# A change to a kernel

A Trainium2 kernel in raw Bass. Each change is traced through the code before it is run; then its result is given, and at the end why.

## The inputs

From the reference program:

~~~python
kernel_name = 'mk_seq_postln_d1_jaxref_r4_6ea376'
~~~

The reference program's inputs, by name, type and shape:

~~~text
L0_attn_x: float32 [1, 4096, 256]
L0_attn_Wqkv_w: float32 [256, 256]
L0_attn_Wqkv_b: float32 [256]
L0_attn_U: float32 [16, 32]
L0_attn_Wo_w: float32 [256, 256]
L0_ffn_w1_w: float32 [1024, 256]
L0_ffn_w1_s: float32 [1024]
L0_ffn_w2_w: float32 [1024, 256]
L0_ffn_w2_s: float32 [1024]
L0_ffn_h1_w: float32 [1024, 1024]
L0_ffn_h1_s: float32 [1024]
L0_ffn_h2_w: float32 [1024, 1024]
L0_ffn_h2_s: float32 [1024]
L0_ffn_w3_w: float32 [256, 1024]
L0_ffn_w3_s: float32 [256]
~~~

## The kernel

This version passes the check below. Parts that the changes do not touch are left out, as marked.

~~~python
# ... lines 1 to 3 stand in the diff
from concourse import mybir
F32, F32R, BF16, I32 = mybir.dt.float32, mybir.dt.float32r, mybir.dt.bfloat16, mybir.dt.int32
ALU = mybir.AluOpType
ACT = mybir.ActivationFunctionType
AX = mybir.AxisListType
P = 128
N, D, H = 4096, 256, 16
DK = D // H
HALF = DK // 2
NT = N // P
QW = 512
NQ = N // QW
TQ = QW // P
HT = NT // H
KT = N // P
DC = D // P
HID = 1024
HC = HID // P
VW = 32
BL = 4
NBLK = H // BL
KQ = 8
KEYS = KQ * P
QPB = KT // KQ
PAIRS = 2 * KT
NB_ALL = NQ * NBLK
SLOTS = 3
RING = 6
ROUND = 1.5 * 2.0 ** 23
# ... lines 33 to 35 left out
WCHUNKS = (2 * DC * HID + 2 * HC * HID + HC * D) // QW
SUM_LOW, SUM_HIGH = 1e-26, 1e37
SHIFT = 0.04
WPIECES = [2 * DC * HID // QW, HC * HID // QW, HC * HID // QW, HC * D // QW]
XT, PR, KT_, KG, KN, KM, QT_, QN = "XT", "PR", "KT", "KG", "KN", "KM", "QT", "QN"
# ... lines 41 to 43 left out
SETUP_AT = {}
for _g, _xt, _pr, _kt, _kg, _kn, _km in ((2, 0, 0, 1, 3, 7, 0), (3, 9, 10, 16, 18, 22, 24), (4, 23, 25, 34, 36, 40, 0),
                                         (5, 41, 42, 48, 50, 54, 56), (6, 55, 57, 66, 68, 72, 0),
                                         (7, 73, 74, 80, 82, 86, 88)):
    for _u, *_v in ((_xt, XT, 0, _g), (_pr, PR, 0, _g), (_pr + 1, PR, 1, _g), (_kt, KT_, 0, _g), (_kt + 1, KT_, 1, _g),
                    (_kg, KG, 0, _g), (_kg + 1, KG, 1, _g), (_kn, KN, 0, _g), (_km, KM, 0, _g)):
        if tuple(_v) not in BEFORE and (_v[0] != KM or _g % 2):
            assert _u not in SETUP_AT
            SETUP_AT[_u] = tuple(_v)
for _g in range(1, NQ):
    _u = 88 + 10 * _g
    SETUP_AT.update({_u: (QT_, 0, _g), _u + 1: (QT_, 1, _g), _u + 5: (QN, 0, _g)})
AFTER = {(PR, 1, 0): [("keys", 0), ("quantise", 1), ("queries", 0)], (QN, 0, 0): [("quantise", 2)], (KM, 0, NQ - 1): [("queries", 1)]}
for _g in range(1, NQ):
    AFTER[PR, 1, _g] = [("keys", _g)]
    if 2 <= _g < NQ - 1:
        AFTER[KG, 1, _g] = [("quantise", _g + 1)]
    if _g < NQ - 1:
# ... lines 62 to 68 stand in the diff
        self.eng, self.sem, self.base, self.n = eng, sem, base, 0
    def did(self, ins):
        ins.then_inc(self.sem, 1)
        self.n += 1
    def settle(self):
        self.eng.wait_ge(self.sem, self.base + self.n)
def postln_block(nc, a, out):
    ctx = ExitStack()
    with ctx:
        def sb(name, shape, dt):
            return ctx.enter_context(nc.sbuf_tensor(name, shape, dt))
        def sem(name):
            return ctx.enter_context(nc.semaphore(name))
        KSD = nc.dram_tensor("KSD", (H, 2 * DK + 1, N), F32).ap()
        QSD = nc.dram_tensor("QSD", (H, 2 * DK + 2, N), F32).ap()
        ident = sb("ident", [P, P], F32)
        identb = sb("identb", [P, P], BF16)
        sgn = sb("sgn", [P, 2, DC, D], BF16)
# ... lines 87 to 97 left out
        same = sb("same", [P, QW], F32)
        flag = sb("flag", [1, 2], I32)
        epsc = sb("epsc", [P, 1], F32)
        def scope(*shapes):
            with ExitStack() as life:
                return [life.enter_context(nc.sbuf_tensor(*shape)) for shape in shapes]
        def weight_tiles(life, exact):
            dt, tag = (F32R, "r") if exact else (F32, "f")
            return [life.enter_context(nc.sbuf_tensor(name + tag, shape, dt)) for name, shape in (
                ("w12", [P, 2, DC, HID]), ("wh1", [P, HC, HID]), ("wh2", [P, HC, HID]), ("w3", [P, HC, D]))]
        def mlp_memory(exact, weights):
            dt, tag, parts = (F32R, "r", 2) if exact else (F32, "f", 1)
            xb, yb, qb2, SL, hf, a, b, x1 = scope(
                ("xb" + tag, [P, XB * TQ, D], F32),
                ("yb" + tag, [P, TQ * D], F32),
                ("qb2" + tag, [P, TQ, D], BF16),
                ("SL" + tag, [P, 2, QW], F32),
                ("hf" + tag, [P, FB, QW], F32),
                ("hidden_a" + tag, [P, parts, HC, QW], dt),
                ("hidden_b" + tag, [P, parts, HC, QW], dt), ("x1T" + tag, [P, parts, DC, QW], dt))
            w12, h1, h2, w3 = weights
# ... lines 119 to 124 stand in the diff
                ("KSL", [P, 2, 2, KEYS], F32R),
                ("QSL", [P, 2, 2, QW], F32R),
                ("V17", [P, NT, H, DK + 1], F32),
                ("accS", [P, QW], F32),
                ("Y", [P, YS, H, DK], F32),
                ("LS", [P, NB_ALL, H], F32),
                ("rl", [P, H], F32))
            mlp[True] = mlp_memory(True, weights)
            MK, MQ, mrow = scope(("MK", [P, N], F32R), ("MQ", [P, N], F32R), ("mrow", [P, 2, P], F32R))
        with ExitStack() as life:
            mlp[False] = mlp_memory(False, weight_tiles(life, False))
        (TD, TP, xg, xq, qb, rq, rk, rkT, sqq, sqk, qhl, khl, sqr, kcr, rotq, rotk, bias, UTt, gblk, ones, nbk,
         kmp) = scope(
            ("TD", [P, 4 * QW], F32), ("TP", [P, 4 * QW], F32),
            ("xg", [P, 2, TQ, D], F32), ("xq", [P, TQ, D], F32), ("qb", [P, TQ, D], BF16),
            ("rq", [P, TQ, H, DK], F32), ("rk", [P, TQ, H, DK], F32), ("rkT", [P, 2, QW], F32),
            ("sqq", [P, 2, QW], F32R), ("sqk", [P, 2, QW], F32R),
            ("qhl", [P, 2, 2, QW], F32R), ("khl", [P, 2, 2, QW], F32R),
            ("sqr", [H, QW], F32R), ("kcr", [H, KEYS], F32R),
# ... lines 144 to 146 left out
        PS = ctx.enter_context(nc.psum_tensor("PS", [P, 8, QW], F32))
        ACC, MISC = PS[:, 6, :], PS[:, 7, :]
        MISCB = MISC.bitcast(BF16).rearrange("p (a b) -> p a b", b=P)
        W = TD[:, 0:1024].rearrange("p (w c d) -> p w c d", w=2, d=D)
        WA = TD[:, 1024:2048].rearrange("p (w c d) -> p w c d", w=2, d=D)
        WB = TP[:, 0:1024].rearrange("p (w c d) -> p w c d", w=2, d=D)
        WSG = TP[:, 1024:1536].bitcast(BF16).rearrange("p (w c d) -> p w c d", w=2, d=D)
        wc = [yq[:, :, :].rearrange("p i d -> p (i d)")[:, k * QW:(k + 1) * QW] for k in range(2)]
        wc16 = [qTb[:, 4 * k:4 * k + 4, :].rearrange("p a b -> p (a b)") for k in range(2)]
        consts_in, weights_in, x_in = sem("consts_in"), sem("weights_in"), [sem(f"x_in{k}") for k in range(2)]
        dve_set, pe_set = sem("dve_set"), sem("pe_set")
        dve_p, dve_c = sem("dve_p"), sem("dve_c")
        x_used, q_ready, proj_saved, qT_saved = sem("x_used"), sem("q_ready"), sem("proj_saved"), sem("qT_saved")
        rq_ready, rk_ready, rk_saved = sem("rq_ready"), sem("rk_ready"), sem("rk_saved")
        setup_full, setup_read = sem("setup_full"), sem("setup_read")
        q_high, k_high, q_abs, k_abs = sem("q_high"), sem("k_high"), sem("q_abs"), sem("k_abs")
        consts_ready, dve_s = sem("consts_ready"), sem("dve_s")
        q_out, k_out = [sem(f"q_out{g}") for g in range(NQ)], [sem(f"k_out{g}") for g in range(NQ)]
        qn_out, consts_out = [sem(f"qn_out{g}") for g in range(NQ)], [sem(f"consts_out{b}") for b in range(NBLK)]
# ... lines 166 to 174 stand in the diff
            for name in ("k_in", "q_in", "y_out"):
                at[name] = [sem(f"{name}{k}_{tag}") for k in range(2)]
            at["rows"] = rows
            return at
        def wait_alone(eng, *waits):
            waits = [(sem, value if isinstance(value, int) else eng.to_reg(value)) for sem, value in waits]
            eng.wait_ge(consts_in, 16)
            for sem, value in waits:
                eng.wait_ge(sem, value)
        first, again = attempt("first", 3 * DK + 1), attempt("again", 3 * DK + 2)
        sums_checked, sums_T, flag_ready = sem("sums_checked"), sem("sums_T"), sem("flag_ready")
        m_in, m_done = sem("m_in"), sem("m_done")
        half_ready = [sem(f"half_ready{k}") for k in range(2)]
        half_used = [sem(f"half_used{k}") for k in range(2)]
        negmax_ready, negmaxT_ready, mrow_high, mrow_ready, mrow_out = (
            sem("negmax_ready"), sem("negmaxT_ready"), sem("mrow_high"), sem("mrow_ready"), sem("mrow_out"))
        final_ready = sem("final_ready")
        y_ready, yT_ready, yT_saved, o_ready = sem("y_ready"), sem("yT_ready"), sem("yT_saved"), sem("o_ready")
        var_ready, std_ready, x1_ready = sem("var_ready"), sem("std_ready"), sem("x1_ready")
        x1T_ready, x1T_saved = sem("x1T_ready"), sem("x1T_saved")
        l_ready = [sem(f"layer{k + 1}_ready") for k in range(4)]
        l_saved = [sem(f"layer{k + 1}_saved") for k in range(4)]
        l_read = [sem(f"layer{k + 1}_read") for k in range(3)]
        silu_saved, x1_split, dve_f = sem("silu_saved"), sem("x1_split"), sem("dve_f")
# ... lines 199 to 209 left out
        def keys_in(at, n0, q):
            b, k = divmod(q, QPB)
            if at is first:
                return b * 160 + (96 if k < 2 else 160)
            return n0 * (QPB * 32) + (q // 2 + 1) * 64
        def scores_pe(pe, at, n0, pair):
            unit, s = divmod(pair, 2)
            b, kt = divmod(unit, KT)
            q, k = divmod(b * KT + kt, KQ)
            if s == 0 and k == 0:
                pe.wait_ge(at["k_in"][q % 2], keys_in(at, n0, q))
            if s == 0 and kt == 0:
                pe.wait_ge(at["q_in"][b % 2], n0 * 32 + (b // 2 + 1) * 64)
            for e in range(2):
                r = slice(64 * e, 64 * e + at["rows"])
                ins = pe.matmul(PS[:, 2 * (pair % SLOTS) + e, :], KSL[r, q % 2, s, k * P:(k + 1) * P],
                                QSL[r, b % 2, s, :], start=True, stop=True, tile_position=(64 * e, 0))
            ins.then_inc(at["scores_ready"], 1)
        def sums_pe(pe, at, unit, hb):
            kt = unit % KT
            c, u = divmod(kt, HT)
            for i in range(BL):
                h = hb * BL + i
                ins = pe.matmul(ACC[i * VW:i * VW + DK + 1, :], V17[:, HT * h + u, c, :],
                                PB[:, (2 * unit + i // 2) % RING, (i % 2) * QW:(i % 2 + 1) * QW],
                                start=kt == 0, stop=kt == KT - 1, tile_position=(0, i * VW))
            ins.then_inc(at["probs_free"], 1)
        def attend_pe(pe, at, n0, blocks, one):
            units = blocks * KT
            for pair in range(SLOTS):
                scores_pe(pe, at, n0, pair)
            for unit in range(units):
                pe.wait_ge(at["probs_ready"], n0 * PAIRS + (2 * unit + 2 + one))
# ... lines 243 to 249 left out
        def attend_act(act, at, n0, blocks, one):
            for pair in range(2 * blocks * KT):
                act.wait_ge(at["scores_ready"], n0 * PAIRS + (pair + 1 + one))
                if pair >= RING or one:
                    act.wait_ge(at["probs_free"], n0 * KT + (max(0, (pair - RING) // 2 + 1) + one))
                slot = 2 * (pair % SLOTS)
                act.activation(PB[:, pair % RING, :], PS[:, slot:slot + 2, :].rearrange("p a b -> p (a b)"),
                               ACT.Exp).then_inc(at["probs_ready"], 1)
        def attend_dve(v, at, n0, blocks, one):
            sums = accS[:, :].rearrange("p (b f) -> p b f", f=VW)
            for b in range(blocks):
                s = Steps(v, at["dve_step"], n0 * 2 + (2 * b + 2 * one))
                v.wait_ge(at["probs_free"], n0 * KT + (b * KT + KT + one))
                if b > 0 or one:
                    v.wait_ge(at["y_ready"], n0 + (b + one))
                v.transpose(accS[:, :], ACC).then_inc(at["acc_saved"], 1)
# ... lines 266 to 271 left out
                v.tensor_tensor(Y[:, b % YS, :, :], sums[:, :, 0:DK], rl[:, :].unsqueeze(2).to_broadcast([P, H, DK]),
                                ALU.mult).then_inc(at["y_ready"], 1)
        y_rows = a["y"].rearrange("(n r) (q c) -> n (r q) c", n=NB_ALL, c=H * DK)
        def load_keys(sp, at, q):
            hb, k = divmod(q % (NBLK * QPB), QPB)
            ks = KSD.rearrange("(s e) r k -> e r s k", e=2)
            for e in range(2):
                for r0, r1, to in ((0, 2 * DK, 0), (DK, 2 * DK, 2 * DK)):
                    sp.dma_start(KSL[64 * e + to:64 * e + to + r1 - r0, q % 2, :, :].bitcast(F32),
                                 ks[e, r0:r1, 2 * hb:2 * hb + 2, k * KEYS:(k + 1) * KEYS]).then_inc(at["k_in"][q % 2], 16)
        def load_consts(sp, at, q):
            hb = q // QPB % NBLK
            ks = KSD.rearrange("(s e) r k -> e r s k", e=2)
            for e in range(2):
                sp.dma_start(KSL[64 * e + 3 * DK:64 * e + 3 * DK + 1, q % 2, :, :].bitcast(F32),
                             ks[e, 2 * DK:2 * DK + 1, 2 * hb:2 * hb + 2, 0:KEYS]).then_inc(at["k_in"][q % 2], 16)
        def load_queries(sp, at, b, j):
            hb = b % NBLK
            qs = QSD.rearrange("(s e) r k -> e r s k", e=2)
            for e in range(2):
                for r0, r1, to in ((0, DK, 0), (0, at["rows"] - DK, DK)):
                    sp.dma_start(QSL[64 * e + to:64 * e + to + r1 - r0, b % 2, :, :].bitcast(F32),
                                 qs[e, r0:r1, 2 * hb:2 * hb + 2, bass.ds(j * QW, QW)]).then_inc(at["q_in"][b % 2], 16)
        def attend_sp(sp, at, n0, j0, blocks, one):
# ... lines 296 to 304 left out
            if one:
                sp_wait(at["scores_ready"], n0 * PAIRS + one)
            load_queries(sp, at, 0, j0)
            for q in range(blocks * QPB):
                if q >= 2:
                    sp_wait(at["scores_ready"], n0 * PAIRS + ((q - 1) * 2 * KQ + one))
# ... lines 311 to 322 left out
        def setup_pe(pe, what, i, g):
# ... lines 324 to 339 left out
            elif what in (KT_, QT_):
                src, ready = (rk, rk_ready) if what == KT_ else (rq, rq_ready)
# ... lines 342 to 348 left out
            elif what in (KN, QN):
                src, ready = (sqk, k_abs) if what == KN else (sqq, q_abs)
# ... lines 351 to 357 left out
        def setup_act(act, what, i, g):
            use = USE[what, i, g]
            bank = PS[:, bank_number[use], :]
            if use < len(BEFORE) and what in (XT, KT_, KG, QT_):
                act.wait_ge(setup_full, use + 1)
                if what == XT:
                    if g:
                        act.wait_ge(setup_full, USE[PR, 1, g - 1] + 1)
                    act.copy(qTb[:, :, :].rearrange("p a b -> p (a b)"), bank.bitcast(BF16)).then_inc(qT_saved, 1)
                elif what == KT_:
                    if g:
                        act.wait_ge(setup_full, USE[KG, i, g - 1] + 1)
                    act.copy(rkT[:, i, :], bank).then_inc(rk_saved, 1)
                else:
                    hl, high, out, count = (khl, k_high, k_out, 128) if what == KG else (qhl, q_high, q_out, 64)
                    if i == 0 and g:
                        act.wait_ge(out[g - 1], count)
                    act.copy(hl[:, 0, i, :], bank).then_inc(high, 1)
            if what == KG and i == 1:
                act.wait_ge(k_high, 2 * g + 2)
                if g:
                    act.wait_ge(setup_full, USE[KN, 0, g - 1] + 1)
                act.activation(sqk[:, :, :], khl[:, 0, :, :].bitcast(F32), ACT.Abs).then_inc(k_abs, 1)
            if what == QT_ and i == 1:
                act.wait_ge(q_high, 2 * g + 2)
                if g:
                    act.wait_ge(setup_full, USE[QN, 0, g - 1] + 1)
                act.activation(sqq[:, :, :], qhl[:, 0, :, :].bitcast(F32), ACT.Abs).then_inc(q_abs, 1)
        def quantise(v, s, g):
# ... lines 387 to 396 left out
            if g:
                v.wait_ge(setup_full, USE[XT, 0, g - 1] + 1)
            v.tensor_scalar(qb[:, :, :], xq[:, :, :], ROUND, -ROUND, ALU.add, ALU.add).then_inc(q_ready, 1)
            v.wait_ge(q_ready, g + 1)
        def rotate_queries(v, s, g):
# ... lines 402 to 410 left out
            if g:
                v.wait_ge(setup_full, USE[QT_, 1, g - 1] + 1)
            v.tensor_tensor(rq[:, :, :, 0:HALF], t[0], t[1], ALU.subtract).then_inc(rq_ready, 1)
            v.tensor_tensor(rq[:, :, :, HALF:DK], t[2], t[3], ALU.add).then_inc(rq_ready, 1)
        def keys_of(x):
            return x.rearrange("p i c f -> p (i c) f").rearrange("p (h k) f -> p h k f", h=TQ // HT)
        def rotate_keys(v, s, g):
# ... lines 418 to 428 left out
            if g:
                v.wait_ge(setup_full, USE[KT_, 1, g - 1] + 1)
            v.tensor_tensor(rkv[:, :, :, 0:HALF], t[0], t[1], ALU.subtract).then_inc(rk_ready, 1)
            v.tensor_tensor(rkv[:, :, :, HALF:DK], t[2], t[3], ALU.add).then_inc(rk_ready, 1)
        def setup_dve(v, s, what, i, g):
# ... lines 434 to 436 left out
            if what == XT:
                if before:
                    v.wait_ge(qT_saved, g + 1)
                    v.nop().then_inc(setup_read, 1)
                else:
                    v.wait_ge(setup_full, use + 1)
                    if g:
                        v.wait_ge(setup_full, USE[PR, 1, g - 1] + 1)
                    v.tensor_copy(qTb[:, :, :].rearrange("p a b -> p (a b)"), bank.bitcast(BF16)).then_inc(qT_saved, 1)
                    v.wait_ge(qT_saved, g + 1)
                    v.nop().then_inc(setup_read, 1)
            elif what == PR:
                m = mx[:, g % 2, :, :]
                v.wait_ge(setup_full, use + 1)
                for k in range(2):
                    ins = v.scalar_tensor_tensor(xq[:, 2 * i + k, :], bank[:, k * D:(k + 1) * D],
                                                 m[:, 2, 2 * i + k:2 * i + k + 1], alpha[:, 0, :], ALU.mult, ALU.mult)
                ins.then_inc(setup_read, 1)
                if i == 1:
                    v.wait_ge(setup_read, use + 1)
                    v.tensor_tensor(V17[:, g * TQ:(g + 1) * TQ, :, 0:DK], xq[:, :, :].rearrange("p i (c f) -> p i c f", f=DK),
                                    bias[:, :].rearrange("p (c f) -> p c f", f=DK).unsqueeze(1).to_broadcast([P, TQ, H, DK]),
                                    ALU.add).then_inc(proj_saved, 1)
                    v.wait_ge(proj_saved, g + 1)
            elif what == KT_:
                if before:
                    v.wait_ge(rk_saved, 2 * g + i + 1)
                    v.nop().then_inc(setup_read, 1)
                else:
# ... lines 466 to 468 left out
                    v.nop().then_inc(setup_read, 1)
            elif what in (KG, QT_):
                hl, high, out, count = (khl, k_high, k_out, 128) if what == KG else (qhl, q_high, q_out, 64)
                v.wait_ge(setup_full, use + 1)
                if i == 0 and g:
                    v.wait_ge(out[g - 1], count)
                    v.wait_ge(k_abs if what == KG else q_abs, g)
# ... lines 476 to 478 left out
                v.tensor_tensor(hl[:, 1, i, :], bank, hl[:, 0, i, :].bitcast(F32), ALU.subtract).then_inc(setup_read, 1)
            elif what == QN:
# ... lines 481 to 483 left out
                v.tensor_copy(sqr[:, :], bank[0:H, :]).then_inc(setup_read, 1)
            elif what == KN:
                v.wait_ge(setup_full, use + 1)
                v.tensor_reduce(kmp[:, 2 * g:2 * g + 2], bank[0:H, :].rearrange("p (u k) -> p u k", u=2), AX.X,
                                ALU.max).then_inc(setup_read, 1)
            elif what == KM:
                v.wait_ge(setup_full, use + 1)
                v.tensor_reduce(kmp[:, H:H + 1], bank[0:H, 0:H], AX.X, ALU.max).then_inc(setup_read, 1)
                v.wait_ge(setup_read, use + 1)
                if g > 1:
                    v.wait_ge(consts_out[g // 2 - 1], 16)
                v.tensor_scalar(kcr[:, :], ones[0:H, :], kmp[:, H:H + 1], -SHIFT, ALU.mult, ALU.mult).then_inc(consts_ready, 1)
# ... lines 496 to 502 left out
        def store_setup(sp, what, i, g):
# ... lines 504 to 506 left out
            if what == KG and i == 1:
                sp.wait_ge(setup_read, USE[KG, 1, g] + 1)
# ... lines 509 to 512 left out
                                "f (c k) -> c f k", c=8), khl[:, p, half, u * 256:(u + 1) * 256].bitcast(F32)).then_inc(k_out[g], 16)
            if what == QT_ and i == 1:
                sp.wait_ge(setup_read, USE[QT_, 1, g] + 1)
                for p in range(2):
                    for half in range(2):
                        sp.dma_start(QSD[8 * half:8 * half + 8, p * DK:(p + 1) * DK, g * QW:(g + 1) * QW],
                                     qhl[:, p, half, :].bitcast(F32)).then_inc(q_out[g], 16)
            if what == QN:
                sp.wait_ge(setup_read, USE[QN, 0, g] + 1)
                sp.dma_start(QSD[:, 2 * DK:2 * DK + 1, g * QW:(g + 1) * QW].rearrange("h a k -> (h a) k"),
                             sqr[:, :].bitcast(F32)).then_inc(qn_out[g], 16)
            if what == KM:
                b = g // 2
                sp.wait_ge(consts_ready, b + 1)
                sp.dma_start(KSD[BL * b:BL * b + BL, 2 * DK:2 * DK + 1, 0:KEYS].rearrange("h a k -> (h a) k"),
                             kcr[BL * b:BL * b + BL, :].bitcast(F32)).then_inc(consts_out[b], 16)
# ... lines 529 to 571 stand in the diff
            v.wait_ge(at["acc_saved"], b + 2)
            s.did(v.reciprocal(rl[:, :], sums[:, :, DK]))
            s.did(v.tensor_copy(LS[:, b, :], sums[:, :, DK]))
            s.settle()
            if b >= YS:
# ... lines 577 to 582 stand in the diff
                    store_setup(sp, *SETUP_AT[unit - 1])
# ... lines 584 to 596 stand in the diff
                    if unit == CONSTS_AT[b]:
                        sp.wait_ge(consts_out[b], 16)
                        load_consts(sp, at, QPB * b)
                    if unit == CONSTS_AT[b] + 6:
                        load_consts(sp, at, QPB * b + 1)
                b = unit // KT
                if unit % KT == 17 and b + 1 < NB_ALL:
                    if (b + 1) % NBLK == 0:
                        sp.wait_ge(q_out[(b + 1) // NBLK], 64)
                        sp.wait_ge(qn_out[(b + 1) // NBLK], 16)
                    load_queries(sp, at, b + 1, (b + 1) // NBLK)
                if unit % KT == 3 and b > 0:
                    spill_first(sp, at, b - 1)
            spill_first(sp, at, NB_ALL - 1)
        def spill_first(sp, at, b):
# ... lines 612 to 630 left out
        def maxima_pe(pe):
            pe.nop().then_inc(m_done, 1)
            for k in range(2):
                pe.nop().then_inc(half_used[k], 1)
            with pe.Fori(0, H) as h:
# ... lines 636 to 645 left out
                pe.transpose(PS[0:NT, 0, 0:P], negmax, ident[:, :]).then_inc(negmaxT_ready, 1)
                pe.nop().then_inc(m_done, 1)
        def maxima_dve(v):
            v.nop().then_inc(mrow_ready, 1)
            v.nop().then_inc(mrow_out, 1)
            with v.Fori(0, H) as h:
# ... lines 652 to 660 left out
                v.tensor_copy(mrow[0:NT, 0, :], PS[0:NT, 0, 0:P]).then_inc(mrow_high, 1)
                v.wait_ge(mrow_high, h + 1)
                v.tensor_tensor(mrow[0:NT, 1, :], PS[0:NT, 0, 0:P], mrow[0:NT, 0, :].bitcast(F32),
                                ALU.subtract).then_inc(mrow_ready, 1)
# ... lines 665 to 675 left out
        def weight_piece(exact, n):
            w12, wh, w3 = mlp[exact][5:8]
            tiles = [w12[:, :, :, :].rearrange("p w c n -> p (w c n)"), wh[0][:, :, :].rearrange("p c n -> p (c n)"),
                     wh[1][:, :, :].rearrange("p c n -> p (c n)"), w3[:, :, :].rearrange("p c n -> p (c n)")]
            for k in range(4):
                if n < WPIECES[k]:
                    return tiles[k][:, n * QW:(n + 1) * QW], w_in[exact][k]
                n -= WPIECES[k]
        def feed_pool(pool, exact):
            if not exact:
                for k in range(4):
                    pool.wait_ge(w_in[True][k], w_count[True][k])
                w12, wh, w3 = mlp[exact][5:8]
                n12, nh = 2 * DC * HID, HC * HID
                for w, dst, at, n in ((0, w12[:, :, :, :].rearrange("p w c n -> p (w c n)"), 0, n12),
# ... lines 691 to 693 left out
                    pool.dma_start(dst, a["mlp"][:, at:at + n]).then_inc(w_in[exact][w], 16)
            for k in range(4):
                pool.wait_ge(w_in[exact][k], w_count[exact][k])
        def feed_sp(sp, exact):
# ... lines 698 to 706 left out
            def load_x(g):
                k = g % XB * TQ
                for s in range(4):
                    sp.dma_start(xb[s * VW:(s + 1) * VW, k:k + TQ, :], x_v[g, s]).then_inc(x_back, 16)
# ... lines 711 to 715 left out
            for g in range(NQ):
# ... lines 717 to 722 left out
                for s in range(4):
                    sp.dma_start(o_v[g, s], xb[s * VW:(s + 1) * VW, k:k + TQ, :]).then_inc(stored, 16)
# ... lines 725 to 729 left out
        def feed_pe(pe, exact):
            _, _, qb2, _, _, w12, wh, w3, hidden, x1p = mlp[exact]
# ... lines 732 to 814 left out
        def feed_act(act, exact):
            _, _, _, SL, hf, _, _, _, hidden, x1p = mlp[exact]
# ... lines 817 to 856 left out
        def feed_dve(v, exact):
            xb, yb, qb2, SL, hf, _, _, _, hidden, x1p = mlp[exact]
            def split(sf, whole, parts, ready):
                sf.did(v.tensor_copy(parts[0], whole))
                sf.settle()
                v.tensor_tensor(parts[1], whole, parts[0], ALU.subtract).then_inc(ready, 1)
# ... lines 863 to 865 left out
            def split_hidden(sf, g, l):
                for o in range(HC):
                    v.wait_ge(l_read[l], g * HC + o + 1)
                    split(sf, hf[:, o % FB, :], [hidden[l % 2][:, r, o, :] for r in range(2)], l_saved[l])
            def part_y(sf, g):
# ... lines 871 to 879 left out
                v.tensor_scalar(qb2[:, :, :], yq[:, :, :], ROUND, -ROUND, ALU.add, ALU.add).then_inc(y_ready, 1)
            def norms(sf, call, x1_of, out_of):
# ... lines 882 to 894 left out
                wait_alone(v, (sf.sem, sf.base + sf.n))
# ... lines 896 to 898 left out
                wait_alone(v, (sf.sem, sf.base + sf.n))
# ... lines 900 to 907 left out
                for k, src, ready in todo:
# ... lines 909 to 911 left out
                    ins.then_inc(ready, 1)
# ... lines 913 to 915 left out
            def gate(sf, g):
                for o in range(HC):
                    v.wait_ge(silu_saved, g * HC + o + 1)
                    v.scalar_tensor_tensor(hf[:, o % FB, :] if exact else hidden[0][:, 0, o, :], PS[:, 2 * (o % 2) + 1, :], s12[:, 1, o:o + 1],
                                           SL[:, o % 2, :], ALU.mult, ALU.mult).then_inc((l_read if exact else l_saved)[0], 1)
                    if exact:
                        v.wait_ge(l_read[0], g * HC + o + 1)
                        split(sf, hf[:, o % FB, :], [hidden[0][:, r, o, :] for r in range(2)], l_saved[0])
            def residual(sf, g):
                xg = xb[:, bass.ds(g % XB * TQ, TQ), :]
                v.wait_ge(l_ready[3], g + 1)
                v.tensor_tensor(yq[:, :, :], out_bank, s3[:, :].unsqueeze(1).to_broadcast([P, TQ, D]),
                                ALU.mult).then_inc(l_saved[3], 1)
# ... lines 929 to 963 left out
        def _(sp):
# ... lines 965 to 972 left out
            for v in BEFORE:
                store_setup(sp, *v)
                if v == (KM, 0, 1):
# ... lines 976 to 981 left out
                    load_queries(sp, first, 0, 0)
                    sp.wait_ge(consts_out[0], 16)
                    for q in range(2):
                        load_consts(sp, first, q)
            first_sp(sp, first)
            with sp.If(sums_left_range(sp)):
                for k in range(2):
                    sp.wait_ge(first["y_out"][k], 16 * (NB_ALL // 2))
                maxima_sp(sp)
                sp.wait_ge(again["dve_step"], 2)
                with sp.Fori(0, NQ) as j:
                    attend_sp(sp, again, j * NBLK, j, NBLK, 1)
                for k in range(2):
                    sp.wait_ge(again["y_out"][k], 16 * (NB_ALL // 2) + 1)
            for k in range(2):
                sp.wait_ge(first["y_out"][k], 16 * (NB_ALL // 2))
            sp.wait_ge(attended, 1)
# ... lines 999 to 1029 stand in the diff
        def _(pe):
            pe.wait_ge(consts_in, 16 * 8)
            pe.wait_ge(dve_set, 3)
            ins = pe.matmul(PS[:, 0, 0:2 * DC], ones[:, 0:P], sm[:, 0, 0:2 * DC], start=True, stop=True)
            ins.then_inc(pe_set, 1)
            pe.wait_ge(dve_set, 7)
            for k in range(2):
                for c in range(DC):
                    ins = pe.matmul(PS[:, 1 + k, c * P:(c + 1) * P], ones[:, 0:P], accS[:, (k * DC + c) * P:(k * DC + c + 1) * P],
                                    start=True, stop=True)
            ins.then_inc(pe_set, 1)
            pe.matmul(PS[:, 3, 0:P], UTt[:, :], UTt[:, :], start=True, stop=True).then_inc(pe_set, 1)
            pe.wait_ge(dve_set, 8)
            for k in range(2):
                for c in range(DC):
                    for r in range(DC):
# ... lines 1046 to 1055 left out
            with pe.If(sums_left_range(pe)):
                maxima_pe(pe)
                pe.nop().then_inc(again["scores_ready"], 1)
                pe.nop().then_inc(again["probs_free"], 1)
# ... lines 1060 to 1063 left out
        def _(act):
# ... lines 1065 to 1067 left out
            with act.If(sums_left_range(act)):
                act.nop().then_inc(again["probs_ready"], 1)
# ... lines 1070 to 1073 left out
        def _(v):
# ... lines 1075 to 1088 left out
            for k in range(4):
                v.tensor_scalar(accS[:, k * P:(k + 1) * P], ident[:, :], sm[:, 1, k:k + 1], None, ALU.mult).then_inc(dve_set, 1)
# ... lines 1091 to 1100 left out
            v.tensor_tensor(WSG, WA, WB, ALU.subtract).then_inc(dve_set, 1)
# ... lines 1102 to 1105 left out
            v.tensor_copy(alpha[:, 0, :], PS[:, 1, 0:D]).then_inc(dve_set, 1)
            v.tensor_copy(alpha[:, 1, :], PS[:, 2, 0:D]).then_inc(dve_set, 1)
            v.tensor_tensor(gblk[:, :], PS[:, 3, 0:P], gblk[:, :], ALU.mult).then_inc(dve_set, 1)
            v.tensor_copy(sgn[:, :, :, :].rearrange("p w c d -> p (w c d)"),
                          MISCB[:, 0:8, :].rearrange("p a b -> p (a b)")).then_inc(dve_set, 1)
            v.memset(ACC, 0.0).then_inc(dve_set, 1)
            v.wait_ge(dve_set, 13)
            s = Steps(v, dve_s)
            quantise(v, s, 0)
            for k in BEFORE:
                setup_dve(v, s, *k)
            v.nop().then_inc(first["acc_saved"], 1)
            first_dve(v, s, first)
            s = Steps(v, dve_c)
            sums = LS[:, :, :].rearrange("p n h -> p (n h)")
            okay = accS[:, :]
            v.wait_ge(first["y_ready"], NB_ALL)
            s.did(v.tensor_scalar(okay, sums, SUM_LOW, None, ALU.is_ge))
            s.settle()
# ... lines 1125 to 1131 stand in the diff
            s.settle()
            v.tensor_scalar(flag[:, :], sm[0:1, 6, 0:2], -1.0, 1.0, ALU.mult, ALU.add).then_inc(flag_ready, 1)
            with v.If(sums_left_range(v)):
                maxima_dve(v)
                for e in range(2):
                    v.memset(KSL[64 * e + 32:64 * e + 64, :, :, :].bitcast(F32), 1.0).then_inc(again["dve_step"], 1)
                v.wait_ge(again["dve_step"], 2)
                v.memset(ACC, 0.0).then_inc(again["acc_saved"], 2)
                v.nop().then_inc(again["y_ready"], 1)
                for k in range(YS):
                    v.nop().then_inc(again["y_out"][k], 1)
                with v.Fori(0, NQ) as j:
                    attend_dve(v, again, j * NBLK, NBLK, 1)
            v.nop().then_inc(attended, 1)
            feed(v, feed_dve)
def kernel(**inputs):
    import concourse.bacc as _bacc
    from concourse.bass_utils import run_bass_kernel_spmd as _run
# ... lines 1150 to 1158 left out
    def rows(w, n):
# ... lines 1160 to 1187 left out
~~~

## The check

Each version is built for the chip and then run in the instruction-level simulator with its race detector on. The run must end, and the outputs must be finite and agree with the reference within bounds. A version can fail by a data race, a semaphore race, a deadlock, NaN or inf, wrong values, a read of memory that it has not written, or a refusal by the build. The simulator fills memory that was never written with NaN and refuses most reads of bytes that still belong to an earlier tile. The race detector takes semaphore waits and drains, with what follows from them, as order. Queue order serves between TensorE's matmuls and transposes, except in the row-tile case below; on another engine it does not order a compute instruction's write after an earlier compute instruction's read, whatever the distance. It also counts as data races, when nothing orders them, two engines on one PSUM bank and 32-partition quadrant, reads included; two matmuls from different row tiles of one tiling mode into one bank and quadrant; and two Pool instructions in which different Q7 cores both read or both write the same 16 partitions, the cores being counted from each operand's start partition. A wait on an engine's compute instruction covers its earlier compute instructions. Most reads of SBUF or PSUM bytes last written under another tensor's name are refused, padding included.

## Change 1, to the kernel above

~~~diff
--- before.py
+++ after.py
@@ -1,3 +1,4 @@
+import itertools
 from contextlib import ExitStack
 import numpy as np
 import concourse.bass as bass
@@ -62,7 +63,26 @@
         AFTER[QN, 0, _g] = [("queries", _g + 1)]
 USE = {_v: _k for _k, _v in enumerate(BEFORE + [SETUP_AT[_u] for _u in sorted(SETUP_AT)])}
 assert len(USE) == len(BEFORE) + len(SETUP_AT)
-SETUP_UNITS = max(SETUP_AT) + 4
+LATE_AT = {1: ((0, 1), (2, 1), (11, 3)), 11: ((5, 1), (9, 1), (19, 1)), 14: ((12, 3), (17, 1), (26, 0)),
+           25: ((22, 1), (24, 0), (30, 3))}
+LATE_BLOCKS = range(7, NB_ALL - 1)
+LATE = [KT * _b + _u for _b in LATE_BLOCKS for _u in LATE_AT]
+LATE_NUMBER = {_u: _k for _k, _u in enumerate(LATE)}
+PLACES = {}
+for _b in LATE_BLOCKS:
+    for _u, _at in LATE_AT.items():
+        for _what, (_v, _place) in zip((0, 1, "sums"), _at):
+            PLACES.setdefault((KT * _b + _v, _place), []).append((_what, KT * _b + _u))
+ACT_PAIRS = [(_u, _s) for _u in range(NB_ALL * KT) for _s in range(1 if _u in LATE_NUMBER else 2)]
+IN_UNIT = {}
+for _p, (_u, _s) in enumerate(ACT_PAIRS):
+    IN_UNIT.setdefault(_u, []).append(_p)
+IN_RING = list(itertools.accumulate((int(_u not in LATE_NUMBER) for _u in range(NB_ALL * KT)), initial=0))
+CHECK_UNITS = [_u for _u in range(166, 260) if _u % KT not in (0, 1, KT - 1)][:WCHUNKS]
+POW2 = (1.0000001192092896, -0.6931469440460205, 0.24022120237350464, -0.05550713092088699, 0.009675541892647743,
+        -0.001327647129073739)
+LOG2E = 1.4426950408889634
+TO_WHOLE = ROUND + 127.0
 KEYS_AT, CONSTS_AT = {1: 24, 2: 56, 3: 88}, {1: 27, 2: 59, 3: 91}
 class Steps:
     def __init__(self, eng, sem, base=0):
@@ -119,6 +139,9 @@
             return xb, yb, qb2, SL, hf, w12, [h1, h2], w3, [a, b], x1
         mlp = {}
         with ExitStack() as life:
+            _, EXP = scope(("below_EXP", [P, (2 * DC + HC) * HID], F32), ("EXP", [P, 7, 2 * QW], F32))
+            late_act, late_dve = [EXP[:, k, :] for k in (0, 1)], [EXP[:, k, :] for k in (2, 3)]
+            ey, et, ee = [EXP[:, k, :] for k in (4, 5, 6)]
             weights = weight_tiles(life, True)
             PB, KSL, QSL, V17, accS, Y, LS, rl = scope(
                 ("PB", [P, RING, 2 * QW], F32),
@@ -166,9 +189,11 @@
         attended = sem("attended")
         y_back, x_back = sem("y_back"), sem("x_back")
         w_in = {e: [sem(f"w_in{k}_{e}") for k in range(4)] for e in (True, False)}
-        w_count = {True: [16 * n for n in WPIECES], False: [16] * 4}
-        wc_in, pool_step, weights_checked = [sem(f"wc_in{k}") for k in range(2)], sem("pool_step"), sem("weights_checked")
+        w_count = {True: [1, 1, 16 * WPIECES[2], 1], False: [16] * 4}
+        wc_in, dve_w, weights_checked = [sem(f"wc_in{k}") for k in range(2)], sem("dve_w"), sem("weights_checked")
         stored = sem("stored")
+        poly_scores, poly_read, poly_ready, late_free, dve_e = (sem("poly_scores"), sem("poly_read"), sem("poly_ready"),
+                                                                sem("late_free"), sem("dve_e"))
         def attempt(tag, rows):
             at = {name: sem(f"{name}_{tag}") for name in (
                 "scores_ready", "probs_ready", "probs_free", "acc_saved", "y_ready", "dve_step")}
@@ -529,43 +554,144 @@
         x_rows = a["x"].rearrange("(t p) d -> p t d", p=P)
         def load_x(sp, g):
             sp.dma_start(xg[:, g % 2, :, :], x_rows[:, g * TQ:(g + 1) * TQ, :]).then_inc(x_in[g % 2], 16)
+        def first_scores_pe(pe, at, pair):
+            unit, s = ACT_PAIRS[pair]
+            b, kt = divmod(unit, KT)
+            q, k = divmod(unit, KQ)
+            if s == 0 and k == 0:
+                pe.wait_ge(at["k_in"][q % 2], keys_in(at, 0, q))
+            if s == 0 and kt == 0:
+                pe.wait_ge(at["q_in"][b % 2], (b // 2 + 1) * 64)
+            for e in range(2):
+                r = slice(64 * e, 64 * e + at["rows"])
+                ins = pe.matmul(PS[:, 2 * (pair % SLOTS) + e, :], KSL[r, q % 2, s, k * P:(k + 1) * P],
+                                QSL[r, b % 2, s, :], start=True, stop=True, tile_position=(64 * e, 0))
+            ins.then_inc(at["scores_ready"], 1)
+        def late_scores_pe(pe, at, unit, e):
+            n = LATE_NUMBER[unit]
+            b = unit // KT
+            q, k = divmod(unit, KQ)
+            pe.wait_ge(at["k_in"][q % 2], keys_in(at, 0, q))
+            if n == 0 and e == 0:
+                pe.wait_ge(setup_read, len(USE))
+            else:
+                pe.wait_ge(poly_read, 2 * n + e)
+            r = slice(64 * e, 64 * e + at["rows"])
+            pe.matmul(MISC, KSL[r, q % 2, 1, k * P:(k + 1) * P], QSL[r, b % 2, 1, :], start=True, stop=True,
+                      tile_position=(64 * e, 0)).then_inc(poly_scores, 1)
+        def first_sums_pe(pe, at, unit):
+            hb, kt = unit // KT % NBLK, unit % KT
+            c, u = divmod(kt, HT)
+            if unit in LATE_NUMBER:
+                pe.wait_ge(poly_ready, LATE_NUMBER[unit] + 1)
+            pe.wait_ge(at["probs_ready"], IN_UNIT[unit][-1] + 1)
+            for i in range(BL):
+                h = hb * BL + i
+                if unit in LATE_NUMBER:
+                    probs = (late_act, late_dve)[i // 2][LATE_NUMBER[unit] % 2]
+                else:
+                    probs = PB[:, (2 * IN_RING[unit] + i // 2) % RING, :]
+                ins = pe.matmul(ACC[i * VW:i * VW + DK + 1, :], V17[:, HT * h + u, c, :],
+                                probs[:, (i % 2) * QW:(i % 2 + 1) * QW],
+                                start=kt == 0, stop=kt == KT - 1, tile_position=(0, i * VW))
+            ins.then_inc(late_free if unit in LATE_NUMBER else at["probs_free"], 1)
         def first_pe(pe, at):
-            units = NB_ALL * KT
+            def place(unit, n):
+                for what, late in PLACES.get((unit, n), []):
+                    if what == "sums":
+                        first_sums_pe(pe, at, late)
+                    else:
+                        late_scores_pe(pe, at, late, what)
             pe.wait_ge(setup_read, len(BEFORE))
             for pair in range(SLOTS):
-                scores_pe(pe, at, 0, pair)
-            for unit in range(units):
-                pe.wait_ge(at["probs_ready"], 2 * unit + 2)
-                for pair in (2 * unit + 3, 2 * unit + 4):
-                    if pair < 2 * units:
-                        scores_pe(pe, at, 0, pair)
+                first_scores_pe(pe, at, pair)
+            for unit in range(NB_ALL * KT):
+                place(unit, 0)
+                for pair in IN_UNIT[unit]:
+                    if pair + SLOTS < len(ACT_PAIRS):
+                        pe.wait_ge(at["probs_ready"], pair + 1)
+                        first_scores_pe(pe, at, pair + SLOTS)
+                    if pair == IN_UNIT[unit][0]:
+                        place(unit, 1)
                 if unit in SETUP_AT:
                     setup_pe(pe, *SETUP_AT[unit])
+                place(unit, 2)
                 if unit % KT == 0:
                     pe.wait_ge(at["acc_saved"], unit // KT + 1)
-                sums_pe(pe, at, unit, unit // KT % NBLK)
+                if unit not in LATE_NUMBER:
+                    first_sums_pe(pe, at, unit)
+                place(unit, 3)
         def first_act(act, at):
-            for pair in range(2 * NB_ALL * KT):
+            for pair, (unit, s) in enumerate(ACT_PAIRS):
                 act.wait_ge(at["scores_ready"], pair + 1)
-                if pair >= RING:
-                    act.wait_ge(at["probs_free"], (pair - RING) // 2 + 1)
+                if unit in LATE_NUMBER:
+                    if LATE_NUMBER[unit] == 0:
+                        act.wait_ge(weights_checked, WCHUNKS)
+                    if LATE_NUMBER[unit] >= 2:
+                        act.wait_ge(late_free, LATE_NUMBER[unit] - 1)
+                    probs = late_act[LATE_NUMBER[unit] % 2]
+                else:
+                    n = 2 * IN_RING[unit] + s
+                    if n >= RING:
+                        act.wait_ge(at["probs_free"], (n - RING) // 2 + 1)
+                    probs = PB[:, n % RING, :]
                 slot = 2 * (pair % SLOTS)
-                act.activation(PB[:, pair % RING, :], PS[:, slot:slot + 2, :].rearrange("p a b -> p (a b)"),
+                act.activation(probs, PS[:, slot:slot + 2, :].rearrange("p a b -> p (a b)"),
                                ACT.Exp).then_inc(at["probs_ready"], 1)
-                if pair % 2 and (pair - 5) // 2 in SETUP_AT:
-                    setup_act(act, *SETUP_AT[(pair - 5) // 2])
+                if s == 1 and unit - 2 in SETUP_AT:
+                    setup_act(act, *SETUP_AT[unit - 2])
+        def exponentials_dve(v, s, unit):
+            k = LATE_NUMBER[unit]
+            for e in range(2):
+                v.wait_ge(poly_scores, 2 * k + e + 1)
+                v.tensor_scalar(ey[:, e * QW:(e + 1) * QW], MISC, LOG2E, -126.0, ALU.mult, ALU.max).then_inc(poly_read, 1)
+            v.wait_ge(poly_read, 2 * k + 2)
+            s.did(v.tensor_scalar(et, ey, 127.0, TO_WHOLE, ALU.min, ALU.add))
+            s.settle()
+            s.did(v.scalar_tensor_tensor(ee, et, TO_WHOLE, ey, ALU.subtract, ALU.subtract))
+            s.settle()
+            s.did(v.tensor_scalar(ey, ee, POW2[5], POW2[4], ALU.mult, ALU.add))
+            s.did(v.tensor_scalar(et.bitcast(I32), et.bitcast(I32), 23, None, ALU.logical_shift_left))
+            s.settle()
+            s.did(v.tensor_tensor(ey, ey, ee, ALU.mult))
+            s.settle()
+            for c in (3, 2, 1):
+                s.did(v.scalar_tensor_tensor(ey, ey, POW2[c], ee, ALU.add, ALU.mult))
+                s.settle()
+            if k >= 2:
+                v.wait_ge(late_free, k - 1)
+            v.scalar_tensor_tensor(late_dve[k % 2], ey, POW2[0], et, ALU.add, ALU.mult).then_inc(poly_ready, 1)
+            v.wait_ge(poly_ready, k + 1)
+        def check_dve(v, s, n):
+            piece, ready = weight_piece(True, n)
+            v.wait_ge(wc_in[n % 2], 16 * (n // 2 + 1))
+            s.did(v.tensor_copy(wc16[0], piece.bitcast(F32)))
+            s.settle()
+            s.did(v.tensor_tensor(wc[0], piece.bitcast(F32), wc16[0], ALU.is_equal))
+            s.settle()
+            s.did(v.tensor_tensor(same[:, :], same[:, :], wc[0], ALU.mult))
+            s.settle()
+            v.nop().then_inc(weights_checked, 1)
+            if n + 1 in itertools.accumulate(WPIECES) and ready is not w_in[True][2]:
+                v.nop().then_inc(ready, 1)
         def first_dve(v, s, at):
-            for unit in range(SETUP_UNITS):
+            e, c = Steps(v, dve_e), Steps(v, dve_w)
+            for unit in range(NB_ALL * KT):
                 if unit in SETUP_AT:
                     setup_dve(v, s, *SETUP_AT[unit])
+                if unit == CHECK_UNITS[0]:
+                    c.did(v.memset(same[:, :], 1.0))
+                    c.settle()
+                if unit in CHECK_UNITS:
+                    check_dve(v, c, CHECK_UNITS.index(unit))
+                if unit in LATE_NUMBER:
+                    exponentials_dve(v, e, unit)
                 if unit % KT == KT - 1:
                     block_dve(v, at, unit // KT)
-            for b in range(SETUP_UNITS // KT, NB_ALL):
-                block_dve(v, at, b)
         def block_dve(v, at, b):
             sums = accS[:, :].rearrange("p (b f) -> p b f", f=VW)
             s = Steps(v, at["dve_step"], 2 * b)
-            v.wait_ge(at["probs_free"], b * KT + KT)
+            v.wait_ge(at["probs_free"], IN_RING[KT * b + KT])
             if b > 0:
                 v.wait_ge(at["y_ready"], b)
             v.transpose(accS[:, :], ACC).then_inc(at["acc_saved"], 1)
@@ -577,6 +703,11 @@
                 v.wait_ge(at["y_out"][b % YS], b // YS * 16)
             v.tensor_tensor(Y[:, b % YS, :, :], sums[:, :, 0:DK], rl[:, :].unsqueeze(2).to_broadcast([P, H, DK]),
                             ALU.mult).then_inc(at["y_ready"], 1)
+        def scored(sp, at, q):
+            sp.wait_ge(at["scores_ready"], IN_UNIT[KQ * q - 1][-1] + 1)
+            n = 2 * len([u for u in LATE if u < KQ * q])
+            if n:
+                sp.wait_ge(poly_scores, n)
         def first_sp(sp, at):
             for unit in range(NB_ALL * KT):
                 if unit - 1 in SETUP_AT:
@@ -584,13 +715,13 @@
                 if unit % KQ == KQ - 2:
                     q = unit // KQ + 2
                     if q < NB_ALL * QPB and q not in [QPB * b for b in KEYS_AT]:
-                        sp.wait_ge(at["scores_ready"], (q - 1) * 2 * KQ)
+                        scored(sp, at, q - 1)
                         load_keys(sp, at, q)
                         if q >= NBLK * QPB and q % QPB < 2:
                             load_consts(sp, at, q)
                 for b in KEYS_AT:
                     if unit == KEYS_AT[b]:
-                        sp.wait_ge(at["scores_ready"], (QPB * b - 1) * 2 * KQ)
+                        scored(sp, at, QPB * b - 1)
                         for g in (2 * b, 2 * b + 1):
                             sp.wait_ge(k_out[g], 128)
                         load_keys(sp, at, QPB * b)
@@ -999,31 +1130,24 @@
             feed(sp, feed_sp)
         @block.gpsimd
         def _(pool):
-            pool.memset(same[:, :], 1.0).then_inc(pool_step, 1)
             pool.wait_ge(setup_read, len(USE))
             pool.wait_ge(q_out[NQ - 1], 64)
             pool.wait_ge(k_out[NQ - 1], 128)
             pool.wait_ge(qn_out[NQ - 1], 16)
             pool.wait_ge(consts_out[NBLK - 1], 16)
-            for n in range(2):
-                pool.dma_start(wc[n], a["mlp"][:, n * QW:(n + 1) * QW]).then_inc(wc_in[n], 16)
+            for n in range(WCHUNKS):
+                pool.wait_ge(first["probs_free"], IN_RING[CHECK_UNITS[n]] - 3)
+                if n >= 2:
+                    pool.wait_ge(weights_checked, n - 1)
+                pool.dma_start(weight_piece(True, n)[0], a["mlp"][:, n * QW:(n + 1) * QW]).then_inc(wc_in[n % 2], 16)
+            pool.wait_ge(late_free, len(LATE))
+            unit = KT * (NB_ALL - 1)
             for n in range(WCHUNKS):
                 piece, ready = weight_piece(True, n)
-                pool.dma_start(piece, a["mlp"][:, n * QW:(n + 1) * QW]).then_inc(ready, 16)
-                k, step = n % 2, 4 * n + 1
-                pool.wait_ge(wc_in[k], 16 * (n // 2 + 1))
-                pool.wait_ge(pool_step, step)
-                pool.tensor_copy(wc16[k], wc[k]).then_inc(pool_step, 1)
-                pool.wait_ge(pool_step, step + 1)
-                pool.tensor_tensor(wc[k], wc[k], wc16[k], ALU.subtract).then_inc(pool_step, 1)
-                pool.wait_ge(pool_step, step + 2)
-                pool.tensor_scalar(wc[k], wc[k], 0.0, None, ALU.is_equal).then_inc(pool_step, 1)
-                pool.wait_ge(pool_step, step + 3)
-                pool.tensor_tensor(same[:, :], same[:, :], wc[k], ALU.mult).then_inc(pool_step, 1)
-                pool.wait_ge(pool_step, step + 4)
-                if n + 2 < WCHUNKS:
-                    pool.dma_start(wc[k], a["mlp"][:, (n + 2) * QW:(n + 3) * QW]).then_inc(wc_in[k], 16)
-            pool.nop().then_inc(weights_checked, 1)
+                if ready is w_in[True][2]:
+                    unit += 1
+                    pool.wait_ge(first["probs_free"], IN_RING[unit])
+                    pool.dma_start(piece, a["mlp"][:, n * QW:(n + 1) * QW]).then_inc(ready, 16)
             pool.wait_ge(attended, 1)
             feed(pool, feed_pool)
         @block.tensor
@@ -1125,7 +1249,7 @@
             s.did(v.scalar_tensor_tensor(okay, sums, SUM_HIGH, okay, ALU.is_le, ALU.mult))
             s.settle()
             v.tensor_reduce(sm[:, 5, 0:1], okay, AX.X, ALU.min).then_inc(sums_checked, 1)
-            v.wait_ge(weights_checked, 1)
+            v.wait_ge(weights_checked, WCHUNKS)
             v.tensor_reduce(sm[:, 5, 1:2], same[:, :], AX.X, ALU.min).then_inc(sums_checked, 1)
             v.wait_ge(sums_T, 1)
             s.did(v.tensor_reduce(sm[0:1, 6, 0:2], MISC[0:1, 0:2 * P].rearrange("p (k n) -> p k n", k=2), AX.X, ALU.min))
~~~

### Trace

1. The hunks, in order.
 - Imports: `itertools`.
 - Module tables: `LATE_AT`, `PLACES`, `ACT_PAIRS`, `IN_UNIT`, `IN_RING`, `CHECK_UNITS` and `POW2` are added; `SETUP_UNITS` goes.
 - Memory: `EXP` [P,7,1024] F32 is scoped over the weight region.
 - Semaphores: `w_count[True]` changes; `dve_w`, `poly_scores`, `poly_read`, `poly_ready`, `late_free` and `dve_e` are added; `pool_step` goes.
 - PE, ACT, DVE: "late" units send the s=1 score pair through `MISC` to a DVE polynomial. The weight check moves to DVE. `block_dve` waits on `IN_RING`.
 - SP: `scored` replaces plain `scores_ready` counts.
 - Pool: loads chunks for checking, then reloads the `w_in[True][2]` pieces.
 - Final wait: `weights_checked` to `WCHUNKS`.

2. Constants. `WPIECES` is 8, 16, 16, 4, so `WCHUNKS` is 44. The last setup unit is 88+70+5 = 163. `CHECK_UNITS` is 166..190 (25) and 194..212 (19), exactly 44. `NB_ALL` is 32, and late blocks 7..30 give 96 late units (relative 1, 11, 14, 25). `IN_RING` has 1025 entries, so `IN_RING[KT * b + KT]` at b=31 is in bounds.

3. `EXP` placement. `below_EXP` holds (4+8)*1024*4 = 48 KiB, the sizes of `w12` (16) plus `wh1` (32). `EXP`'s 28 KiB therefore falls inside `wh2` (32 KiB), which belongs to `w_in[True][2]`. Does any stale name get read? `late_act` is written by ACT, `ey`, `et`, `ee` and `late_dve` by DVE, each before its first read and under `EXP`. Afterwards Pool rewrites all 16 chunks of `wh2`, so the later reader finds that name. `w12`, `wh1` and `w3` lie outside `EXP`. Footprint does not grow past the 88 KiB of weights.

4. Who may write there first? The region also holds the setup tiles. Pool waits `setup_read, len(USE)` and the four store semaphores before its first load. ACT's first late write waits `weights_checked, WCHUNKS`. DVE's first `ey` write, at unit 225, follows its own settled checks. The reload waits `late_free, len(LATE)`; PE raised that after `poly_ready` and `probs_ready`, which cover the DVE scratch and ACT writes. Closed.

5. Weight check. Chunk n uses `wc_in[n % 2]`, and for n≥2 Pool waits `weights_checked, n - 1`, so chunk n-2 has been checked and each semaphore has one DMA in flight. This respects the Trainium skill's DMA page on two DMAs sharing a semaphore. DVE waits 16*(n//2+1): 16 at n=0 and 1, 352 at n=42 and 43. Cumulative counts are 8, 24, 40, 44, so nops raise `w_in` 0, 1 and 3 once and skip 2, which gets 16*16 from the reload. That matches `[1, 1, 16 * WPIECES[2], 1]`. `wc16[0]` overlays `qTb`, whose last PE reader was the g=7 PR, waited on through `setup_full`. Each DVE read follows a `settle`.

6. Can the check hang? Chunk 0 wants `probs_free` ≥ 163, the sums of unit 162, needing `acc_saved` 6 from `block_dve(4)` at unit 159. Chunk 25 (unit 194) wants 191, with `block_dve(5)` already passed at unit 191. Chunk 43 wants 209. None needs later DVE work. Closed.

7. PB ring. ACT writes slot n = 2*IN_RING+s and waits `(n - RING) // 2 + 1`: n=6 waits 1, n=7 waits 1. PE reads `(2 * IN_RING[unit] + i // 2) % RING`, the same slot. Only non-late sums raise `probs_free`, in ring order. PE scores pair+3 into pair's banks after `probs_ready` pair+1. ACT's setup slot, formerly (pair-5)//2 at pair 2u+1, is u-2, unchanged.

8. `MISC`. Late score (n,e) waits `poly_read` ≥ 2n+e; the first waits for setup. PE issue order per block is 1e0@0, 1e1@2, 11e0@5, 11e1@9, 14e0@12, 14e1@17, 25e0@22, 25e1@24, which is number order. DVE waits `poly_scores` 2k+e+1. Halves e=0 and e=1 come from row tiles 0 and 64 into one bank, a hazard named by the Trainium skill's PSUM page; the `poly_read` wait separates every consecutive pair. Later DVE arithmetic does not touch `MISC`.

9. Accumulation. Late sums run at 11, 19, 26 and 30, after kt=0 with `start` and before kt=31 with `stop`. The next block's first late sum is after its `acc_saved` wait. `block_dve` waits for the kt=31 sums, which are later on PE than every late sum of the block, and a wait covers earlier matmuls.

10. Late buffers, two deep. With m counting late blocks, k=4m+2 (unit 14) waits `late_free` 4m+1, the sums of unit 1 at PE unit 11. k=4m+3 waits 4m+2, unit 11's sums at 19. k=4m and 4m+1 wait on the previous block's sums at 26 and 30. ACT uses the same counts. PE reaches units 11 and 19 before it needs unit 14's or 25's ACT result. No cycle.

11. Key loads. At SP relative unit 14, key group 3 waits for all units below 16, so late unit 14's e1 at PE unit 17. Does PE need group 3 before that? At 17, first pair plus three is at most unit 18 or 19, which is group 2, loaded at SP 6 after late unit 1's e1 at PE 2. Unit 25's e0 at 22 then waits group 3. The load at SP 30 needs 25's e1 at 24. Query reload at SP 17 follows the SP 14 wait, so the previous block's late scores are done. The q_in wait for a block was executed before its place (0,1), when unit 0 was scored.

12. The exponential. `et` is 1.5*2^23+127+round(y); shifting its int bits left 23 leaves (127+r)<<23, i.e. 2^r, since r+127 lies in 1..254. `ee` is round(y)-y, so 2^(y-r) = 2^(-ee), and the alternating signs of `POW2` fit. The Horner order is c5, c4, times ee, then c3, c2, c1, then c0 and times `et`. Every dependent step is followed by `settle`; the two unsettled neighbours write `ey` and `et` separately and read `ee` and `et`. Raw-bit shifting is described by the Trainium skill's DVE operand page: shifts are exact on the 32-bit lane and an immediate is a raw pattern. Head mapping: s=1 is i//2=1, and half e is i%2, agreeing with the `ey` halves.

13. Operand legality: DVE reads one PSUM input into SBUF F32; Pool touches no PSUM; the Pool DMA into F32R is an SWDGE cast. The check now compares the cast piece instead of the raw float; values already exact in bf16 compare equal. Consumers of `w_count` in the feed of PE are left out, so only `feed_pool` is confirmed to use the table.

14. Weighing: no fault is met. The riskiest new access is the two row tiles writing `MISC` beside DVE reads, closed by `pe.wait_ge(poly_read, 2 * n + e)`; next is `EXP` over `wh2`, closed by the reload after `pool.wait_ge(late_free, len(LATE))`. The residue lies in the hidden feed lines. The forecast is a pass.

Verdict before the run: it passes the check (chance of passing: 84 in 100).

### Result

The version passed the check. It also gave the right result on a Trainium2 chip.

## Why change 1 passed

A near version failed with a semaphore race:

~~~text
SemaphoreRace: DVE (I-27191) waits for semaphore $154 w_in0_True >= 16, which can be met by Pool (I-1859) (incremented it to 16) and also by Pool (I-1863) (incremented it to 48): on hardware the wait may pass after either.
~~~

From that version to this one:

~~~diff
--- before.py
+++ after.py
@@ -190,6 +190,6 @@
         y_back, x_back = sem("y_back"), sem("x_back")
         w_in = {e: [sem(f"w_in{k}_{e}") for k in range(4)] for e in (True, False)}
-        w_count = {True: [16 * n * (1 + (k == 2)) for k, n in enumerate(WPIECES)], False: [16] * 4}
-        dve_w, weights_checked = sem("dve_w"), sem("weights_checked")
+        w_count = {True: [1, 1, 16 * WPIECES[2], 1], False: [16] * 4}
+        wc_in, dve_w, weights_checked = [sem(f"wc_in{k}") for k in range(2)], sem("dve_w"), sem("weights_checked")
         stored = sem("stored")
         poly_scores, poly_read, poly_ready, late_free, dve_e = (sem("poly_scores"), sem("poly_read"), sem("poly_ready"),
@@ -626,4 +626,6 @@
                 act.wait_ge(at["scores_ready"], pair + 1)
                 if unit in LATE_NUMBER:
+                    if LATE_NUMBER[unit] == 0:
+                        act.wait_ge(weights_checked, WCHUNKS)
                     if LATE_NUMBER[unit] >= 2:
                         act.wait_ge(late_free, LATE_NUMBER[unit] - 1)
@@ -663,6 +665,5 @@
         def check_dve(v, s, n):
             piece, ready = weight_piece(True, n)
-            first_of_tile = sum(WPIECES[:w_in[True].index(ready)])
-            v.wait_ge(ready, 16 * (n - first_of_tile + 1))
+            v.wait_ge(wc_in[n % 2], 16 * (n // 2 + 1))
             s.did(v.tensor_copy(wc16[0], piece.bitcast(F32)))
             s.settle()
@@ -672,4 +673,6 @@
             s.settle()
             v.nop().then_inc(weights_checked, 1)
+            if n + 1 in itertools.accumulate(WPIECES) and ready is not w_in[True][2]:
+                v.nop().then_inc(ready, 1)
         def first_dve(v, s, at):
             e, c = Steps(v, dve_e), Steps(v, dve_w)
@@ -1134,7 +1137,8 @@
             pool.wait_ge(consts_out[NBLK - 1], 16)
             for n in range(WCHUNKS):
-                pool.wait_ge(first["probs_free"], IN_RING[CHECK_UNITS[n]] - 1)
-                piece, ready = weight_piece(True, n)
-                pool.dma_start(piece, a["mlp"][:, n * QW:(n + 1) * QW]).then_inc(ready, 16)
+                pool.wait_ge(first["probs_free"], IN_RING[CHECK_UNITS[n]] - 3)
+                if n >= 2:
+                    pool.wait_ge(weights_checked, n - 1)
+                pool.dma_start(weight_piece(True, n)[0], a["mlp"][:, n * QW:(n + 1) * QW]).then_inc(wc_in[n % 2], 16)
             pool.wait_ge(late_free, len(LATE))
             unit = KT * (NB_ALL - 1)
~~~

The tightest place is the weight check: Pool loads 44 chunks while DVE reads them. Each load raises `wc_in[n % 2]` by 16, and DVE waits `16 * (n // 2 + 1)`. `pool.wait_ge(weights_checked, n - 1)` keeps this unambiguous: chunk n starts only after DVE has checked chunk n-2, the last user of that semaphore. One transfer per semaphore is then in flight, and the earlier wait has already passed.

The near version put every chunk of a tile on that tile's own `ready` semaphore, with waits of 16 per chunk. Pool was paced only by `first["probs_free"]`, which says nothing about DVE having passed its wait or about the earlier load having landed. The message shows DVE waiting for `w_in0_True >= 16`, while I-1859 brings it to 16 and I-1863 to 48, a third load on the same count. The rule is in the message, and in the Trainium skill's DMA page: two transfers in flight on one semaphore can satisfy a wait before the earlier one has landed. The near version on a chip: not run.

`w_in` 0, 1 and 3 now rise once, by a DVE nop after the tile's last check. `w_in[True][2]` gets 16 reloads, and the printed waiter asks only for the full 256.

The trace in hindsight. The forecast was right. Step 5 decided it: it closed the very hazard of the near version, with `weights_checked, n - 1` leaving one transfer per `wc_in` semaphore, and waits recounted as 16 at the first two chunks and 352 at the last two. Step 14 ranked `MISC` as riskier, but step 8 had closed that too.



Step 13 left the consumers of `w_count` in the PE feed open, since those lines are left out; the pass settles that for the simulator, and the right result on the chip agrees with it. Step 4's claim about the setup tiles also leans on partly omitted setup code. The pass raises no fault there.

To carry over. When one engine streams loads that another consumes chunk by chunk through counted waits, check that the loader waits for the consumer's progress, or for the earlier load to land, before it reuses a semaphore. Pacing by an unrelated counter does not make an intermediate count unambiguous.
